# A change to a kernel

A Trainium2 kernel in raw Bass. Each change is traced through the code before it is run; then its result is given, and at the end why.

## The inputs

From the reference program:

~~~python
kernel_name = 'mk_xattn_seq_d4_seqx_r4_04d732'
~~~

The reference program's inputs, by name, type and shape:

~~~text
x: float32 [2, 512, 512]
ctx_2048: float32 [2, 1024, 512]
mask_Bx1xSxS2_ff0: float32 [2, 1, 512, 1024]
mask_BxS2_ik0: int32 [2, 1024]
L0_xattn_w_q: float32 [512, 512]
L0_xattn_w_k: float32 [512, 512]
L0_xattn_w_v: float32 [512, 512]
L0_xattn_w_o: float32 [512, 512]
L0_xattn_alpha: float32 []
L1_xattn_Wq: float32 [512, 512]
L1_xattn_bq: float32 [512]
L1_xattn_Wk: float32 [512, 128]
L1_xattn_bk: float32 [128]
L1_xattn_Wv: float32 [512, 128]
L1_xattn_bv: float32 [128]
L1_xattn_Wo: float32 [512, 512]
L1_xattn_bo: float32 [512]
L1_xattn_gamma: float32 [512]
L1_xattn_beta: float32 [512]
L2_xattn_ln1_scale: float32 [512]
L2_xattn_ln1_offset: float32 [512]
L2_xattn_wq1: float32 [512, 2048]
L2_xattn_bq1: float32 [2048]
L2_xattn_wk1: float32 [512, 2048]
L2_xattn_bk1: float32 [2048]
L2_xattn_wv1: float32 [512, 2048]
L2_xattn_bv1: float32 [2048]
L2_xattn_wo1: float32 [2048, 512]
L2_xattn_bo1: float32 [512]
L2_xattn_bias_k1: float32 [1, 1, 16, 128]
L2_xattn_bias_v1: float32 [1, 1, 16, 128]
L2_xattn_ln2_scale: float32 [512]
L2_xattn_ln2_offset: float32 [512]
L2_xattn_wq2: float32 [512, 2048]
L2_xattn_bq2: float32 [2048]
L2_xattn_wk2: float32 [512, 2048]
L2_xattn_bk2: float32 [2048]
L2_xattn_wv2: float32 [512, 2048]
L2_xattn_bv2: float32 [2048]
L2_xattn_wo2: float32 [2048, 512]
L2_xattn_bo2: float32 [512]
L2_xattn_bias_k2: float32 [1, 1, 16, 128]
L2_xattn_bias_v2: float32 [1, 1, 16, 128]
L2_xattn_ln_mlp_scale: float32 [512]
L2_xattn_ln_mlp_offset: float32 [512]
L2_xattn_w_fc1: float32 [512, 2048]
L2_xattn_b_fc1: float32 [2048]
L2_xattn_w_fc2: float32 [2048, 512]
L2_xattn_b_fc2: float32 [512]
L3_xattn_q_w: float32 [512, 512]
L3_xattn_q_b: float32 [512]
L3_xattn_kv_w: float32 [512, 1024]
L3_xattn_kv_b: float32 [1024]
L3_xattn_out_w: float32 [512, 512]
L3_xattn_out_b: float32 [512]
L3_xattn_postnorm_w: float32 [512]
L3_xattn_mlp_w1: float32 [512, 2048]
L3_xattn_mlp_b1: float32 [2048]
L3_xattn_mlp_w2: float32 [2048, 512]
L3_xattn_mlp_b2: float32 [512]
~~~

## The kernel

This version passes the check below. Parts that the changes do not touch are left out, as marked.

~~~python
from contextlib import ExitStack
import numpy as np
import concourse.bass as bass
from concourse import mybir
F32 = mybir.dt.float32
F32R = mybir.dt.float32r
I32 = mybir.dt.int32
ACT = mybir.ActivationFunctionType
ALU = mybir.AluOpType
AX = mybir.AxisListType
P = 128
B = 2
NQ = 512
NK = 1024
D = 512
KC = D // P
LT = NQ // P
ST = NK // P
F = 2048
BLOCKED = -3.0e38
AHEAD = 52 * 1024
ENGINES = 5
# ... lines 23 to 25 left out
class Slots:
    def __init__(self, sem, name, slots, jobs, mixed=False):
# ... lines 28 to 43 left out
        before = n - self.slots
# ... lines 45 to 49 left out
    def wait_free(self, eng, g, n, done=()):
        self._wait(eng, g, [self._free(n)] + [self._done(m) for m in done])
    def wait_done(self, eng, g, *done):
        self._wait(eng, g, [self._done(m) for m in done])
    def wait_full(self, eng, g, n):
        eng.wait_ge(self.full, g * self.jobs + (self.jobs + n + 1))
    def wait_full_before(self, eng, g, n):
        eng.wait_ge(self.full, g * self.jobs + (n + 1))
    def freed(self, n):
        return self.free[n % self.slots] if self.mixed else self.free[0]
def build(nc, t, out):
    ctx = ExitStack()
    sems = {}
    def sem(name):
        if name not in sems:
            sems[name] = ctx.enter_context(nc.semaphore(name))
        return sems[name]
    with ctx:
        uid = [0]
        def sb(stack, name, shape, dt=F32):
            uid[0] += 1
            return stack.enter_context(nc.sbuf_tensor(f"{name}_{uid[0]}", shape, dt))
        class Pair:
            def __init__(self, stack, name, shape):
                self.h = sb(stack, name + "_hi", shape, F32R)
                self.l = sb(stack, name + "_lo", shape, F32R)
            def __getitem__(self, key):
                return self.h[key], self.l[key]
# ... lines 78 to 82 left out
        def mm3(pe, o, a, b, start, stop):
            pe.matmul(o, a[0], b[0], start=start, stop=False, skip_group_check=True)
            pe.matmul(o, a[0], b[1], start=False, stop=False, skip_group_check=True)
            return pe.matmul(o, a[1], b[0], start=False, stop=stop, skip_group_check=True)
        def as_f32(ap):
            return ap.bitcast(F32)
        ps = ctx.enter_context(nc.psum_tensor("ps", [P, 8, 512], F32))
        S_BANK, T_BANK, R_BANK = 0, 4, 6
        ident = sb(ctx, "ident", [P, P])
        X = sb(ctx, "X", [P, LT, D])
        XT = Pair(ctx, "XT", [P, KC, NQ])
        CT = Pair(ctx, "CT", [P, KC, NK])
        ones_row = sb(ctx, "ones_row", [1, P], F32R)
        ones_32 = sb(ctx, "ones_32", [P, 32])
        ident_r = sb(ctx, "ident_r", [P, P], F32R)
        zero_col = sb(ctx, "zero_col", [P, 1])
        alpha = sb(ctx, "alpha", [P, 1])
        vec_rows = []
        at = {}
        n_rows = [0]
        def column(name, src):
            n, w = src.shape
            if n_rows[0] % P + n > P:
                n_rows[0] += P - n_rows[0] % P
            at[name] = n_rows[0]
            vec_rows.append((n_rows[0], n, 0, w, src))
            n_rows[0] += n
# ... lines 110 to 120 stand in the diff
        column("lns_m", chunked("L2_xattn_ln_mlp_scale"))
        column("lno_m", chunked("L2_xattn_ln_mlp_offset"))
        column("b1_2", chunked("L2_xattn_b_fc1"))
        column("b1_3", chunked("L3_xattn_mlp_b1"))
        column("qb_3", chunked("L3_xattn_q_b"))
        kvb = t["L3_xattn_kv_b"].rearrange("(c p two) -> two c p", p=P, two=2)
        column("kb_3", kvb[0])
        column("vb_3", kvb[1])
        column("pn_3", chunked("L3_xattn_postnorm_w"))
        for i in "12":
            column("bq_2" + i, chunked(f"L2_xattn_bq{i}"))
            column("bk_2" + i, chunked(f"L2_xattn_bk{i}"))
            column("xk_2" + i, t[f"L2_xattn_bias_k{i}"].rearrange("a b h k -> (a b h) k"))
            column("xv_2" + i, t[f"L2_xattn_bias_v{i}"].rearrange("a b h k -> (a b h) k"))
        n_vt = -(-n_rows[0] // P)
        cols = sb(ctx, "cols", [P, n_vt * P])
        s_vec = sem("vectors_loaded")
        s_const = sem("constants_made")
        s_pool = sem("pool_own")
        s_vt = sem("vectors_turned")
        s_cols = sem("columns_ready")
        TOUCHED[:] = [sem("touched")]
        signals = [0]
        stage_done = sem("stage_done")
        def new_barrier(engines=ENGINES):
            signals[0] += engines
            return signals[0]
        def barrier(eng, s, b):
            apart(eng)
            eng.drain().then_inc(stage_done, 1)
            eng.wait_ge(stage_done, b * signals[0] + s)
            apart(eng)
# ... lines 153 to 156 left out
        def add(sp, pool, pe, act, dve):
            stages.append({"sp": sp, "pool": pool, "pe": pe, "act": act, "dve": dve})
        class Turn:
# ... lines 160 to 179 left out
            def act(self, act, b):
                b = self.round_of(b)
                for n, (c, h) in enumerate(self.jobs):
# ... lines 183 to 185 left out
                    if self.scale is None:
                        act.activation(hi, bank, ACT.Copy).then_inc(self.hi, 1)
# ... lines 188 to 192 left out
            def dve(self, dve, b):
                b = self.round_of(b)
                for n, (c, h) in enumerate(self.jobs):
                    dve.wait_ge(self.hi, b * len(self.jobs) + n + 1)
                    src = ps[:, T_BANK + n % 2, :] if self.scale is None else self.tmp[:, n % 2, :]
# ... lines 198 to 268 left out
        def l0_sp(sp, b, s=bar):
# ... lines 270 to 415 left out
        def narrow(tag, acc, dh, rep, keys, scale, c_bq, c_bk, c_bv, w_q, w_k, w_v, w_o, bo, row_mask):
# ... lines 417 to 438 left out
            raw_q, raw_o = sb(own, tag + "_raw_q", [P, KC, P]), sb(own, tag + "_raw_o", [P, groups, D])
# ... lines 440 to 443 left out
            qs = sb(own, tag + "_qs", [P, NS, NQ], F32R)
            ks = sb(own, tag + "_ks", [P, n_ks, keys], F32R)
            sel_q, sel_k = Pair(own, tag + "_selq", [P, NS, P]), Pair(own, tag + "_selk", [kw, n_ks, P])
            k_ones = sb(own, tag + "_kones", [P, 1])
            nmx = sb(own, tag + "_nmx", [P, 2, LT, P], F32R)
            pt = sb(own, tag + "_pt", [P, 4, 4, NQ])
            if ones_in_v:
                rz = sb(own, tag + "_rz", [P, NQ])
                a32 = sb(own, tag + "_a32", [P, NQ])
# ... lines 453 to 456 left out
            madd = sb(own, tag + "_mask", [P, LT if row_mask else 1, keys])
# ... lines 458 to 534 left out
            pv_done = sem(tag + "_pv_done")
            rz_done, att_hi, att_done = (sem(tag + x) for x in ("_rz_done", "_att_hi", "_att_done"))
            loaded = {k: sem(f"{tag}_loaded_{k}") for k in ("kv", "q", "o", "b", "m")}
            split = {k: sem(f"{tag}_split_{k}") for k in ("kv", "q", "o")}
# ... lines 539 to 547 left out
                a32_done, zb_done = sem(tag + "_a32_done"), sem(tag + "_zb_done")
# ... lines 549 to 556 left out
                mask_ready = sem(tag + "_mask_ready")
# ... lines 558 to 561 left out
            O_BANK, Z_BANK = 4, 5
# ... lines 563 to 653 left out
            def pe_(pe, b):
# ... lines 655 to 665 left out
                with pe.Fori(0, C) as c:
                    g = b * C + c
                    for x in plan:
# ... lines 669 to 762 left out
                        elif x[0] == "zb":
                            pe.wait_ge(oz_free, g * groups + (x[1] + 2))
                            pe.wait_ge(rz_done, g * groups + (x[1] + 1))
                            pe.matmul(ps[:, Z_BANK, :], sum_rows[:, :], a32[:, :], start=True, stop=True,
                                      skip_group_check=True).then_inc(zb_done, 1)
# ... lines 768 to 795 left out
            def act_(act, b):
# ... lines 797 to 800 left out
                with act.Fori(0, C) as c:
                    g = b * C + c
                    for x in plan:
                        if x[0] == "k":
# ... lines 805 to 808 left out
                            act.activation(kd.h[:, x[1] * 512:(x[1] + 1) * 512], bank(x[-1])[0:kw, :], ACT.Identity,
                                           bias=cols[0:kw, bass.ds(c + c_bk, 1)])
                            act.activation(k32[:, x[1] * 512:(x[1] + 1) * 512], bank(x[-1])[0:kw, :], ACT.Identity,
                                           bias=cols[0:kw, bass.ds(c + c_bk, 1)]).then_inc(ring.freed(x[-1]), 1)
                        elif x[0] == "q":
                            ring.wait_full(act, g, x[-1])
                            apart(act)
                            act.activation(qd.h[:, :], bank(x[-1]), ACT.Identity,
                                           bias=cols[:, bass.ds(c + c_bq, 1)])
                            act.activation(q32, bank(x[-1]), ACT.Identity,
                                           bias=cols[:, bass.ds(c + c_bq, 1)]).then_inc(ring.freed(x[-1]), 1)
# ... lines 820 to 828 left out
                        elif x[0] == "ks":
                            _, u, h, m = x
                            ring.wait_full(act, g, m)
                            act.activation(ks[:, u, h * 512:(h + 1) * 512], bank(m), ACT.Identity,
                                           bias=k_ones[:, :]).then_inc(ring.freed(m), 1)
# ... lines 834 to 836 left out
                        elif x[0] == "st":
# ... lines 838 to 848 left out
                            bias = mcol[:, v:v + 1] if not row_mask and v < ST else zero_col[:, :]
                            act.activation(pt[:, t_ % 4, j, :], ps[:, j, :], ACT.Exp, bias=bias,
                                           scale=1.0).then_inc(tile.freed(m), 1)
                        elif x[0] == "oz":
# ... lines 853 to 859 left out
                            act.activation(att.h[:, grp, :], a32[:, :], ACT.Identity,
                                           bias=cols[:, bass.ds(c * groups + (c_bv + grp), 1)]).then_inc(att_hi, 1)
                barrier(act, done, b)
            def dve_(dve, b):
# ... lines 864 to 877 left out
                with dve.Fori(0, C) as c:
                    g = b * C + c
                    for x in plan:
# ... lines 881 to 888 left out
                        elif x[0] == "s":
# ... lines 890 to 894 left out
                            dve.tensor_tensor_reduce(
                                unused[:, m % s_slots, :].rearrange("p (h w) -> p h w", h=n_hf), ps[:, s0_:s0_ + n_hf, :],
                                madd[:, lt if row_mask else 0, :].rearrange("p (h w) -> p h w", h=n_hf),
                                1.0, BLOCKED, ALU.add, ALU.max, mx[:, r % 2, lt:lt + 1]).then_inc(score.freed(m), 1)
                            if lt == LT - 1:
# ... lines 900 to 906 left out
                                dve.tensor_scalar(nmx[:, i % 2, :, col], mx[:, r % 2, :], -1.0, None,
                                                  ALU.mult).then_inc(max_hi, 1)
                                dve.wait_ge(max_hi, g * heads + r + 1)
                                dve.scalar_tensor_tensor(out=nmx[:, i % 2, :, col + 1], in0=mx[:, r % 2, :], scalar=-1.0,
                                                         in1=as_f32(nmx[:, i % 2, :, col]), op0=ALU.mult,
                                                         op1=ALU.subtract).then_inc(max_done, 1)
                        elif x[0] == "add" and x[1] % ZG:
                            t_ = x[1]
                            for j in range(4):
                                tile.wait_done(dve, g, 4 * t_ + j)
                                if t_ % ZG == 1:
                                    if j == 0:
                                        dve.wait_ge(z_done, g * (T // ZG) + (t_ // ZG + 1))
                                    first = pt[:, (t_ - 1) % 4, j, :]
                                else:
                                    dve.wait_ge(added, g * 3 * T + (16 + adds_before(t_) - 7 + j))
                                    first = zt[:, j, :]
                                dve.tensor_tensor(zt[:, j, :], first, pt[:, t_ % 4, j, :], ALU.add).then_inc(added, 1)
                        elif x[0] == "st" and masked(4 * x[1] + x[2]):
                            m = 4 * x[1] + x[2]
                            tile.wait_full(dve, g, m)
                            dve.tensor_tensor(ps[:, x[2], :], ps[:, x[2], :], mt[:, x[1] % n_st, :],
                                              ALU.add).then_inc(mask_added, 1)
                        elif x[0] == "pv" and ones_in_v and x[1] % n_st == n_st - 1:
                            dve.wait_ge(pv_done, g * T + (x[1] + 5))
                            dve.tensor_copy(a32[:, :], ps[:, O_BANK, :]).then_inc(oz_free, 1)
                        elif x[0] == "oz":
# ... lines 934 to 936 left out
                            else:
                                dve.wait_ge(z_done, g * (T // ZG) + ((grp + 1) * (n_st // ZG) + 1))
                            dve.reciprocal(rz[:, :], ps[:, Z_BANK, :]).then_inc(rz_done, 1)
                            dve.wait_ge(rz_done, g * groups + grp + (2 if ones_in_v else 1))
                            if ones_in_v:
                                dve.tensor_tensor(a32[:, :], a32[:, :], rz[:, :], ALU.mult).then_inc(a32_done, 1)
                            else:
                                dve.tensor_tensor(a32[:, :], ps[:, O_BANK, :], rz[:, :], ALU.mult).then_inc(oz_free, 1)
                            dve.wait_ge(att_hi, g * groups + grp + 1)
                            dve.scalar_tensor_tensor(out=att.l[:, grp, :], in0=a32[:, :],
                                                     scalar=cols[:, bass.ds(c * groups + (c_bv + grp), 1)],
                                                     in1=as_f32(att.h[:, grp, :]), op0=ALU.add,
                                                     op1=ALU.subtract).then_inc(att_done, 1)
                        elif x[0] == "o":
                            _, lt, m = x
                            ring.wait_full(dve, g, m)
                            dve.tensor_tensor(acc[:, lt, :], bank(m), acc[:, lt, :], ALU.add).then_inc(ring.freed(m), 1)
                    dve.drain()
                dve.wait_ge(last_full, b + 1)
                for lt in range(LT):
                    dve.tensor_tensor(acc[:, lt, :], ps[:, lt, :], acc[:, lt, :], ALU.add)
# ... lines 958 to 963 stand in the diff
            H, C = 16, 8
            SC = float(1.0 / np.sqrt(np.float32(P)))
            W = {"k": t["L2_xattn_wk" + i_], "q": t["L2_xattn_wq" + i_], "v": t["L2_xattn_wv" + i_],
                 "o": t["L2_xattn_wo" + i_]}
            c_bq, c_bk, c_xk, c_xv = (at[n + "_2" + i_] for n in ("bq", "bk", "xk", "xv"))
            raw = sb(own, tag + "_raw", [P, 2, 1024])
            w = {k: Pair(own, f"{tag}_w{k}", [P, KC, 256] if k != "o" else [P, 2, D]) for k in "kqvo"}
            att = Pair(own, tag + "_att", [P, NQ])
            vrow = sb(own, tag + "_vrow", [P, 2, 256])
            crow = sb(own, tag + "_crow", [1, D])
            rz = sb(own, tag + "_rz", [P, 2, LT])
            kt, qt = Pair(own, tag + "_k", [P, 2, NK]), Pair(own, tag + "_q", [P, 2, NQ])
            vv = Pair(own, tag + "_v", [P, ST, 256])
            v32 = sb(own, tag + "_v32", [P, 2, 2, 256])
            prob = sb(own, tag + "_p", [P, 2, LT, NK])
            pt = Pair(own, tag + "_pt", [P, 4, NQ])
            cv = sb(own, tag + "_cv", [P, 256])
            xk_hl, xk_h0 = (sb(own, tag + n, [P, H, 2], F32R) for n in ("_xk_hl", "_xk_h0"))
            xv = Pair(own, tag + "_xv", [P, 2])
            xl = sb(own, tag + "_xl", [P, 2, LT])
            crow_p = Pair(own, tag + "_crowp", [1, D])
            mx, nm, z, ex, zx = (sb(own, tag + n, [P, 2, LT]) for n in ("_mx", "_nm", "_z", "_ex", "_zx"))
# ... lines 986 to 1000 left out
            for u in range(2):
                turned = 2
                if u == 1:
# ... lines 1004 to 1007 left out
                    turned = LT
# ... lines 1009 to 1016 left out
            turn = Slots(sem, tag + "_turn", 2, 2 * ST)
# ... lines 1018 to 1020 left out
            v_hi, v_done = sem(tag + "_v_hi"), sem(tag + "_v_done")
            own_d = sem(tag + "_dve_own")
            loaded = {k: sem(f"{tag}_loaded_{k}") for k in "kqvo"}
            rows_loaded, crow_loaded = sem(tag + "_rows_loaded"), sem(tag + "_crow_loaded")
            cv_done, xv_done, xk_done = (sem(tag + x) for x in ("_cv_done", "_xv_done", "_xk_done"))
            split = {k: sem(f"{tag}_split_{k}") for k in "kqvo"}
# ... lines 1027 to 1031 left out
            done = new_barrier()
# ... lines 1033 to 1039 left out
            def sp_(sp, b):
                bb = b * 2 + nth
                sp.dma_start(crow[:, :], t["L2_xattn_bo" + i_].unsqueeze(0)).then_inc(crow_loaded, 16)
                with sp.Fori(0, C) as c:
                    g = bb * C + c
                    for i, name in enumerate("kqvo"):
                        sp.wait_ge(split["vokq"[i]], g + (1 if i < 2 else 2))
                        sp.dma_start(raw_of(i, name), view(name)[c, :, :, :]).then_inc(loaded[name], 16)
                        if i == 1:
                            sp.wait_ge(cv_done, g + 1)
                            for r, src in enumerate((t["L2_xattn_bv" + i_].rearrange("(c n) -> c n", n=256),
                                                     t["L2_xattn_bias_v" + i_].rearrange("a b (c h) k -> (a b c) (h k)", h=2))):
                                sp.dma_start(vrow[:, r, :], src[c, :].unsqueeze(0).broadcast_to([P, 256])
                                             ).then_inc(rows_loaded, 16)
                barrier(sp, done, b)
            def pool_(pool, b):
                bb = b * 2 + nth
                for z_ in (att.h[:, :], att.l[:, :], w["o"].h[:, 1, :], w["o"].l[:, 1, :]):
                    pool.memset(as_f32(z_), 0.0)
                pool.memset(rz[:, 1, :], 0.0)
                pool.drain().then_inc(cleared, 1)
                with pool.Fori(0, C) as c:
                    g = bb * C + c
                    for i, name in enumerate("kqvo"):
                        pool.wait_ge(loaded[name], g * 16 + 16)
                        if name == "o":
                            ring.wait_full(pool, g, last_use[name])
                        else:
                            ring.wait_full_before(pool, g, last_use[name])
                        hi, lo = w[name][:, :, :]
                        apart(pool)
                        pool.tensor_copy(hi, raw_of(i, name))
                        pool.drain()
                        pool.tensor_tensor(lo, raw_of(i, name), as_f32(hi), ALU.subtract).then_inc(split[name], 1)
                barrier(pool, done, b)
            def pe_(pe, b):
# ... lines 1076 to 1315 left out
        def norm(tag, src, eps, c_scale, c_shift, rms=False, first=None):
# ... lines 1317 to 1330 left out
            done = new_barrier(3)
            def sp_(sp, b):
                if first:
                    for i in range(2):
                        sp.dma_start(gb[:, i, :], first[i].unsqueeze(0).broadcast_to([P, D])).then_inc(rows_ld, 16)
            def pool_(pool, b):
                pass
            def pe_(pe, b):
                pe.wait_ge(xn_done, b * norms[0] + (nth + 1))
                turn_n.pe(pe, b)
                barrier(pe, done, b)
            def act_(act, b):
                for r in range(rounds):
                    act.wait_ge(var_done, b * norms[1] + (round0 + r + 1))
                    act.activation(sd[:, :], ve[:, :], ACT.Sqrt).then_inc(sqrt_done, 1)
                turn_n.act(act, b)
                barrier(act, done, b)
            def dve_(dve, b):
# ... lines 1349 to 1387 left out
        def mlp(nth, func, w1, w2, c_b1, b2, last):
            tag = "mlp"
            own = ExitStack()
            C = F // P // 2
            raw1, raw2 = sb(own, tag + "_raw1", [P, 2, KC, P]), sb(own, tag + "_raw2", [P, 2, D])
            p1 = [Pair(own, f"{tag}_w1{i}", [P, KC, P]) for i in range(2)]
            brow = sb(own, tag + "_b2", [1, D])
# ... lines 1395 to 1408 left out
            done = new_barrier()
            def sp_(sp, b):
                bb = b * 2 + nth
                sp.dma_start(brow[:, :], b2.unsqueeze(0)).then_inc(b_ld, 16)
                with sp.Fori(0, C) as c:
                    g = bb * C + c
                    for i in range(2):
                        sp.wait_ge(sp1[i], g + 1)
                        sp.dma_start(raw1[:, i, :, :], w1.rearrange("(k p) (c n) -> c p k n", p=P, n=P)[c * 2 + i, :, :, :]
                                     ).then_inc(ld1[i], 16)
                        sp.wait_ge(sp2[i], g + 1)
                        sp.dma_start(raw2[:, i, :], w2.rearrange("(c p) n -> c p n", p=P)[c * 2 + i, :, :]
                                     ).then_inc(ld2[i], 16)
                if last:
                    sp.wait_ge(sum_done, bb + 1)
                    sp.dma_start(out[b, :, :].rearrange("(r p) d -> p r d", p=P), res[:, :, :]).then_inc(stored, 16)
                    sp.wait_ge(stored, b * 16 + 16)
                barrier(sp, done, b)
            def pool_(pool, b):
                bb = b * 2 + nth
                with pool.Fori(0, C) as c:
                    g = bb * C + c
                    for i in range(2):
                        pool.wait_ge(ld1[i], g * 16 + 16)
                        ring.wait_full_before(pool, g, i)
                        apart(pool)
                        pool.tensor_copy(p1[i].h[:, :, :], raw1[:, i, :, :])
                        pool.drain()
                        pool.tensor_tensor(p1[i].l[:, :, :], raw1[:, i, :, :], as_f32(p1[i].h[:, :, :]),
                                           ALU.subtract).then_inc(sp1[i], 1)
                barrier(pool, done, b)
            def pe_(pe, b):
                bb = b * 2 + nth
                pe.wait_ge(b_done, bb + 1)
                for lt in range(LT):
                    pe.matmul(ps[:, lt, :], ones_row[:, :], browp.h[:, :], start=True, stop=False, skip_group_check=True)
                    pe.matmul(ps[:, lt, :], ones_row[:, :], browp.l[:, :], start=False, stop=False,
                              skip_group_check=True)
                with pe.Fori(0, C) as c:
                    g = bb * C + c
                    for i in range(2):
                        pe.wait_ge(sp1[i], g + 2)
                        ring.wait_free(pe, g, i)
                        for k in range(KC):
                            j = mm3(pe, ps[:, R_BANK + i, :], p1[i][:, k, :], XT[:, k, :], k == 0, k == KC - 1)
                        j.then_inc(ring.full, 1)
                    for i in range(2):
                        pe.wait_ge(sp2[i], g + 2)
                        pe.wait_ge(hid_done, g * 2 + i + 1)
                        for lt in range(LT):
                            j = mm3(pe, ps[:, lt, :], gp[:, i, lt * P:(lt + 1) * P], p2[i][:, :], False, False)
                        j.then_inc(prod_done, 1)
                barrier(pe, done, b)
            def act_(act, b):
                bb = b * 2 + nth
                with act.Fori(0, C) as c:
                    g = bb * C + c
                    for i in range(2):
                        ring.wait_full(act, g, i)
                        act.wait_ge(prod_done, g * 2 + i + 1)
                        apart(act)
                        act.activation(g32[:, i, :], ps[:, R_BANK + i, :], func,
                                       bias=cols[:, bass.ds(c * 2 + (c_b1 + i), 1)]).then_inc(ring.freed(i), 1)
                barrier(act, done, b)
            def dve_(dve, b):
# ... lines 1474 to 1476 left out
                dve.drain()
                dve.tensor_tensor(browp.l[:, :], brow[:, :], as_f32(browp.h[:, :]), ALU.subtract).then_inc(b_done, 1)
                with dve.Fori(0, C) as c:
                    g = bb * C + c
                    for i in range(2):
# ... lines 1482 to 1485 left out
                        dve.tensor_tensor(p2[i].l[:, :], raw2[:, i, :], as_f32(p2[i].h[:, :]),
                                          ALU.subtract).then_inc(sp2[i], 1)
                    for i in range(2):
# ... lines 1489 to 1491 left out
                        dve.tensor_tensor(gp.l[:, i, :], g32[:, i, :], as_f32(gp.h[:, i, :]),
                                          ALU.subtract).then_inc(hid_done, 1)
                dve.wait_ge(prod_done, bb * (2 * C) + (2 * C + 2))
                for lt in range(LT):
                    dve.tensor_tensor(res[:, lt, :], ps[:, lt, :], X[:, lt, :], ALU.add)
                dve.drain().then_inc(sum_done, 1)
                barrier(dve, done, b)
            add(sp_, pool_, pe_, act_, dve_)
            own.close()
        turn_1 = Turn(X, XT)
        bar = new_barrier(3)
        def turn_stage(turner, s):
            def sp_(sp, b):
                pass
            def pool_(pool, b):
                pass
            def pe_(pe, b):
                turner.pe(pe, b)
                barrier(pe, s, b)
            def act_(act, b):
                turner.act(act, b)
                barrier(act, s, b)
            def dve_(dve, b):
                turner.dve(dve, b)
# ... lines 1516 to 1523 stand in the diff
        wide("2")
        norm("n3", X, 1e-5, at["lns_m"], at["lno_m"])
        mlp(0, ACT.Gelu, t["L2_xattn_w_fc1"], t["L2_xattn_w_fc2"], at["b1_2"], t["L2_xattn_b_fc2"], False)
        turn_3 = Turn(X, XT)
        turn_stage(turn_3, new_barrier(3))
        l3 = ExitStack()
        acc3 = sb(l3, "acc3", [P, LT, D])
        narrow("l3", acc3, 32, 1, NK + NQ, 1.0 / 32, at["qb_3"], at["kb_3"], at["vb_3"], t["L3_xattn_q_w"],
               t["L3_xattn_kv_w"], None, t["L3_xattn_out_w"], t["L3_xattn_out_b"], False)
        norm("n4", acc3, 1e-6, at["pn_3"], None, rms=True)
        mlp(1, ACT.Gelu_apprx_tanh, t["L3_xattn_mlp_w1"], t["L3_xattn_mlp_w2"], at["b1_3"], t["L3_xattn_mlp_b2"], True)
        l3.close()
        pre = ExitStack()
        vec = sb(pre, "vec", [P, n_vt, P])
        pre.close()
        vec_clear = sem("vec_clear")
        def before_sp(sp):
            sp.wait_ge(vec_clear, 1)
            for r0_, n_, c_, w_, src in vec_rows:
                sp.dma_start(vec[r0_ % P:r0_ % P + n_, r0_ // P, c_:c_ + w_], src,
                             allow_slow_non_contiguous=src.ap[-1][0] != 1).then_inc(s_vec, 16)
            sp.dma_start(alpha[:, :], t["L0_xattn_alpha"].unsqueeze(0).broadcast_to([P, 1])).then_inc(s_vec, 16)
        def before_pool(pool):
            pool.memset(vec[:, :, :], 0.0).then_inc(vec_clear, 1)
            pool.memset(ident[:, :], 0.0).then_inc(s_pool, 1)
# ... lines 1549 to 1553 left out
            pool.memset(as_f32(ones_row[:, :]), 1.0).then_inc(s_const, 1)
        def before_pe(pe):
            for ring_ in {r.full.name: r for r in credits}.values():
                ring_.credit(pe)
            for s in {s.name: s for s in extra_credits}.values():
                pe.sem_inc(s, 1)
            for s, n in deep_credits.values():
                pe.sem_inc(s, n)
            pe.wait_ge(s_const, 4)
            pe.wait_ge(s_vec, 16 * (len(vec_rows) + 1))
# ... lines 1564 to 1566 left out
        def before_dve(dve):
            dve.wait_ge(s_vt, 1)
            dve.tensor_copy(ident_r[:, :], ident[:, :]).then_inc(s_cols, 1)
            dve.tensor_copy(cols[:, :], ps[:, 0, 0:n_vt * P]).then_inc(s_cols, 1)
        block = ctx.enter_context(nc.Block())
        def all_stages(eng, name):
            eng.wait_ge(s_cols, 2)
# ... lines 1574 to 1608 left out
~~~

## The check

Each version is built for the chip and then run in the instruction-level simulator with its race detector on. The run must end, and the outputs must be finite and agree with the reference within bounds. A version can fail by a data race, a semaphore race, a deadlock, NaN or inf, wrong values, a read of memory that it has not written, or a refusal by the build. The simulator fills memory that was never written with NaN and refuses most reads of bytes that still belong to an earlier tile.

## Change 1, to the kernel above

~~~diff
--- before.py
+++ after.py
@@ -110,11 +110,13 @@
         def chunked(name, w=P):
             return t[name].rearrange("(c p) -> c p", p=w)
         column("bq_1", chunked("L1_xattn_bq"))
-        column("bk_1", chunked("L1_xattn_bk", 32))
+        column("bk_1", chunked("L1_xattn_bk"))
         at["bv_1"] = n_rows[0]
-        for rep in range(4):
-            vec_rows.append((n_rows[0], 8, rep * 32, 16, t["L1_xattn_bv"].rearrange("(g d) -> g d", g=8)))
-        n_rows[0] += 8
+        for half in range(2):
+            for rep in range(4):
+                vec_rows.append((n_rows[0], 4, half * 64 + rep * 16, 16,
+                                 t["L1_xattn_bv"].rearrange("(c h d) -> h c d", c=4, h=2)[half]))
+        n_rows[0] += 4
         for i in "12":
             column("lns_" + i, chunked(f"L2_xattn_ln{i}_scale"))
             column("lno_" + i, chunked(f"L2_xattn_ln{i}_offset"))
@@ -958,6 +960,359 @@
                 barrier(dve, done, b)
             add(sp_, pool_, pe_, act_, dve_)
             own.close()
+        def grouped():
+            tag = "g"
+            own = ExitStack()
+            C, HEADS, DH, KV = 4, 8, 16, 8
+            U = 5
+            STEPS = C * 32
+            TAIL = 16
+            LAG_E, LAG_T, LAG_PV = 1, 3, 8
+            KQ = 2 + C
+            w_q, w_k, w_v, w_o = (t["L1_xattn_W" + x] for x in "qkvo")
+            c_bq, c_bk, c_bv = at["bq_1"], at["bk_1"], at["bv_1"]
+            mask = sb(own, tag + "_mask", [P, LT, NK])
+            units = sb(own, tag + "_units", [P, U, NK])
+            first = ExitStack()
+            kd, vt = Pair(first, tag + "_k", [P, NK]), sb(first, tag + "_vt", [P, NK])
+            raw_k, raw_v = (sb(first, tag + "_raw_" + x, [P, KC, P]) for x in "kv")
+            wk, wv = (Pair(first, tag + "_w" + x, [P, KC, P]) for x in "kv")
+            first.close()
+            turned = sb(own, tag + "_turned", [P, 2, ST, NQ])
+            parts = sb(own, tag + "_parts", [P, 4, NQ])
+            qs = sb(own, tag + "_qs", [P, 2, 4, NQ], F32R)
+            ks = sb(own, tag + "_ks", [P, C, NK], F32R)
+            vd = sb(own, tag + "_vd", [P, ST, KV, 48])
+            qd = Pair(own, tag + "_q", [P, NQ])
+            wq, wo = Pair(own, tag + "_wq", [P, KC, P]), Pair(own, tag + "_wo", [P, D])
+            raw_q, raw_o = sb(own, tag + "_raw_q", [P, KC, P]), sb(own, tag + "_raw_o", [P, D])
+            rzx, rzb = sb(own, tag + "_rzx", [P, LT, P]), sb(own, tag + "_rzb", [P, NQ])
+            a32, att = sb(own, tag + "_a32", [P, NQ]), Pair(own, tag + "_att", [P, NQ])
+            brow = sb(own, tag + "_bo", [P, D])
+            nmx = sb(own, tag + "_nmx", [P, U])
+            z, rz = sb(own, tag + "_z", [P, 2, LT, HEADS]), sb(own, tag + "_rz", [P, LT, HEADS])
+            fold = sb(own, tag + "_fold", [P, 32])
+            bq_s = sb(own, tag + "_bqs", [P, C])
+            loaded = {k: sem(f"{tag}_loaded_{k}") for k in ("kv", "q", "o", "b", "m")}
+            split = {k: sem(f"{tag}_split_{k}") for k in ("kv", "q", "o")}
+            mask_ready, made = sem(tag + "_mask_ready"), sem(tag + "_constants_made")
+            pre_full, kq_hi, kq_done, v_done = (sem(tag + x) for x in ("_pre_full", "_kq_hi", "_kq_done", "_v_done"))
+            ks_ready, qs_ready = sem(tag + "_ks_ready"), sem(tag + "_qs_ready")
+            s_full, s_free = sem(tag + "_scores_full"), sem(tag + "_scores_free")
+            e_done = sem(tag + "_exp_done")
+            t_full = [sem(f"{tag}_turn_full{i}") for i in range(2)]
+            t_free = [sem(f"{tag}_turn_free{i}") for i in range(2)]
+            pv_done, o_free = sem(tag + "_pv_done"), sem(tag + "_o_free")
+            ring_full, ring_free = sem(tag + "_ring_full"), sem(tag + "_ring_free")
+            rz_done, rzx_done, rzb_done = (sem(tag + x) for x in ("_rz_done", "_rzx_done", "_rzb_done"))
+            a32_done, att_hi, att_done = (sem(tag + x) for x in ("_a32_done", "_att_hi", "_att_done"))
+            done = new_barrier()
+            O_BANK, W_BANK = 6, 7
+            ring = ps[:, W_BANK, :]
+            ring_at, ring_in = {}, {q: [] for q in range(STEPS + TAIL)}
+            n_ring = 0
+            ring_at["q", 0] = n_ring
+            n_ring += 1
+            for c in range(C + 1):
+                todo = []
+                if c:
+                    todo += [(4, ("rzb", c - 1)), (7, ("fold", c - 1))] + [(10 + lt, ("o", c - 1, lt)) for lt in range(LT)]
+                if c + 1 < C:
+                    todo.append((19, ("q", c + 1)))
+                for at_, x in todo:
+                    ring_at[x] = n_ring
+                    ring_in[c * 32 + at_].append(x)
+                    n_ring += 1
+            def upto(eng, s, n):
+                if n > 0:
+                    eng.wait_ge(s, n)
+            def ring_turn(pe, b, x):
+                upto(pe, ring_free, b * n_ring + ring_at[x])
+            def ring_wait(eng, b, x):
+                eng.wait_ge(ring_full, b * n_ring + ring_at[x] + 1)
+            def sp_(sp, b):
+                sp.dma_start(raw_k[:, :, :], w_k.rearrange("(k p) n -> p k n", p=P)).then_inc(loaded["kv"], 16)
+                sp.dma_start(raw_v[:, :, :], w_v.rearrange("(k p) n -> p k n", p=P)).then_inc(loaded["kv"], 16)
+                for c in range(C):
+                    g = b * C + c
+                    upto(sp, split["q"], g)
+                    sp.dma_start(raw_q[:, :, :], w_q.rearrange("(k p) (c n) -> c p k n", p=P, n=P)[c, :, :, :]
+                                 ).then_inc(loaded["q"], 16)
+                    if c == 0:
+                        sp.dma_start(mask[:, :, :], t["mask_Bx1xSxS2_ff0"][b, 0, :, :].rearrange("(r p) s -> p r s", p=P)
+                                     ).then_inc(loaded["m"], 16)
+                        sp.dma_start(brow[:, :], t["L1_xattn_bo"].unsqueeze(0).broadcast_to([P, D])
+                                     ).then_inc(loaded["b"], 16)
+                    upto(sp, split["o"], g)
+                    sp.dma_start(raw_o[:, :], w_o.rearrange("(c p) n -> c p n", p=P)[c, :, :]).then_inc(loaded["o"], 16)
+                barrier(sp, done, b)
+            def split_q(pool, b, c):
+                pool.wait_ge(loaded["q"], (b * C + c) * 16 + 16)
+                pool.tensor_scalar(raw_q[:, :, :], raw_q[:, :, :], 0.25, None, ALU.mult)
+                pool.drain()
+                pool.tensor_copy(wq.h[:, :, :], raw_q[:, :, :])
+                pool.drain()
+                pool.tensor_tensor(wq.l[:, :, :], raw_q[:, :, :], as_f32(wq.h[:, :, :]), ALU.subtract).then_inc(split["q"], 1)
+            def pool_(pool, b):
+                pool.memset(vd[:, :, :, :], 0.0)
+                pool.memset(fold[:, :], 0.0)
+                pool.drain()
+                for j in range(4):
+                    pool.tensor_tensor(fold[:, :], fold[:, :], ident[:, 32 * j:32 * j + 32], ALU.add)
+                    pool.drain()
+                pool.tensor_scalar(bq_s[:, :], cols[:, c_bq:c_bq + C], 0.25, None, ALU.mult)
+                pool.drain().then_inc(made, 1)
+                pool.wait_ge(loaded["kv"], b * 32 + 32)
+                for w, raw in ((wk, raw_k), (wv, raw_v)):
+                    pool.tensor_copy(w.h[:, :, :], raw[:, :, :])
+                    pool.drain()
+                    pool.tensor_tensor(w.l[:, :, :], raw[:, :, :], as_f32(w.h[:, :, :]), ALU.subtract).then_inc(split["kv"], 1)
+                split_q(pool, b, 0)
+                pool.wait_ge(kq_done, b * KQ + 2)
+                for kv in range(KV):
+                    for blk, src in enumerate((kd.h, kd.l, kd.h)):
+                        at_ = 64 * (kv % 2) + DH * blk
+                        pool.dma_start(ks[at_:at_ + DH, kv // 2, :], src[kv * DH:(kv + 1) * DH, :]
+                                       ).then_inc(ks_ready, 16)
+                for c in range(C):
+                    g = b * C + c
+                    pool.wait_ge(kq_done, b * KQ + c + 3)
+                    for u in range(HEADS):
+                        for blk, src in enumerate((qd.h, qd.h, qd.l)):
+                            at_ = 64 * (u // 4) + DH * blk
+                            pool.dma_start(qs[at_:at_ + DH, c % 2, u % 4, :], src[u * DH:(u + 1) * DH, :]
+                                           ).then_inc(qs_ready, 16)
+                    if c == 0:
+                        pool.wait_ge(loaded["m"], b * 16 + 16)
+                        for lt in range(LT):
+                            pool.tensor_scalar(mask[:, lt, :], mask[:, lt, :], -1.0e38, None,
+                                               ALU.max).then_inc(mask_ready, 1)
+                    if c + 1 < C:
+                        ring_wait(pool, b, ("q", c))
+                        split_q(pool, b, c + 1)
+                    if c:
+                        pool.wait_ge(rz_done, g)
+                        pool.tensor_copy(rzx[:, :, :].rearrange("p l (u d) -> p (l u) d", d=DH),
+                                         rz[:, :, :].rearrange("p l u -> p (l u)").unsqueeze(2).broadcast_to(
+                                             [P, LT * HEADS, DH])).then_inc(rzx_done, 1)
+                        ring_wait(pool, b, ("o", c - 1, LT - 1))
+                    pool.wait_ge(loaded["o"], g * 16 + 16)
+                    pool.tensor_copy(wo.h[:, :], raw_o[:, :])
+                    pool.drain()
+                    pool.tensor_tensor(wo.l[:, :], raw_o[:, :], as_f32(wo.h[:, :]), ALU.subtract).then_inc(split["o"], 1)
+                pool.wait_ge(rz_done, b * C + C)
+                pool.tensor_copy(rzx[:, :, :].rearrange("p l (u d) -> p (l u) d", d=DH),
+                                 rz[:, :, :].rearrange("p l u -> p (l u)").unsqueeze(2).broadcast_to(
+                                     [P, LT * HEADS, DH])).then_inc(rzx_done, 1)
+                barrier(pool, done, b)
+            def pe_q(pe, b, c, ks_of):
+                for k in ks_of:
+                    i = mm3(pe, ring, wq[:, k, :], XT[:, k, :], k == 0, k == KC - 1)
+                if k == KC - 1:
+                    i.then_inc(ring_full, 1)
+            def pe_(pe, b):
+                for n, w in ((0, wk), (1, wv)):
+                    pe.wait_ge(split["kv"], b * 2 + n + 1)
+                    for h in range(2):
+                        for k in range(KC):
+                            i = mm3(pe, ps[:, 2 * n + h, :], w[:, k, :], CT[:, k, h * 512:(h + 1) * 512],
+                                    k == 0, k == KC - 1)
+                        i.then_inc(pre_full, 1)
+                pe.wait_ge(split["q"], b * C + 1)
+                ring_turn(pe, b, ("q", 0))
+                pe_q(pe, b, 0, range(KC))
+                for h in range(2):
+                    pe.wait_ge(v_done, b * 4 + h + 1)
+                    for q in range(4):
+                        i = pe.transpose(ps[:, T_BANK + h, q * P:(q + 1) * P],
+                                         vt[:, (4 * h + q) * P:(4 * h + q + 1) * P], ident[:, :])
+                    i.then_inc(pre_full, 1)
+                pe.wait_ge(kq_done, b * KQ + 2)
+                pe.wait_ge(v_done, b * 4 + 4)
+                pe.wait_ge(made, b + 1)
+                for q in range(STEPS + TAIL):
+                    c = q // 32
+                    if q < STEPS:
+                        n, i_, u = b * STEPS + q, q % 4, q % 32 // 4
+                        if q == 0:
+                            pe.wait_ge(ks_ready, (b + 1) * KV * 3 * 16)
+                        if q % 32 == 0:
+                            pe.wait_ge(qs_ready, (b * C + c + 1) * HEADS * 3 * 16)
+                        upto(pe, s_free, n - 1)
+                        p0 = 64 * (u // 4)
+                        for h in range(2):
+                            i = pe.matmul(ps[:, 2 * (q % 2) + h, :],
+                                          qs[p0:p0 + 3 * DH, c % 2, u % 4, i_ * P:(i_ + 1) * P],
+                                          ks[p0:p0 + 3 * DH, c, h * 512:(h + 1) * 512],
+                                          start=True, stop=True, skip_group_check=True)
+                        i.then_inc(s_full, 1)
+                    k = q - LAG_T
+                    if 0 <= k < STEPS:
+                        n = b * STEPS + k
+                        pe.wait_ge(e_done, n + 1)
+                        for h in range(2):
+                            upto(pe, t_free[h], n)
+                            for v in range(4):
+                                i = pe.transpose(ps[:, T_BANK + h, v * P:(v + 1) * P],
+                                                 units[:, k % U, (4 * h + v) * P:(4 * h + v + 1) * P], ident[:, :])
+                            i.then_inc(t_full[h], 1)
+                    hd, h = divmod(q - LAG_PV, 4)
+                    if 0 <= hd < C * HEADS and h < 2:
+                        pair = b * (C * 4) + hd // 2
+                        pe.wait_ge(t_free[h], b * STEPS + 4 * hd + 4)
+                        if hd % 2 == 0 and h == 0:
+                            upto(pe, o_free, pair)
+                        for j in range(4):
+                            v, kv = 4 * h + j, hd // 4
+                            lhs = vd[:, v, kv, 16:48] if hd % 2 == 0 else vd[:, v, kv, 0:32]
+                            i = pe.matmul(ps[32 * j:32 * j + 32, O_BANK, :], lhs, turned[:, hd % 2, v, :],
+                                          start=hd % 2 == 0 and h == 0, stop=hd % 2 == 1 and h == 1,
+                                          skip_group_check=True)
+                        i.then_inc(pv_done, 1)
+                    if q % 32 in (16, 17, 18) and c + 1 < C:
+                        if q % 32 == 16:
+                            pe.wait_ge(split["q"], b * C + c + 2)
+                            ring_turn(pe, b, ("q", c + 1))
+                        pe_q(pe, b, c + 1, (q % 32 - 16,))
+                    for x in ring_in[q]:
+                        if x[0] == "q":
+                            pe_q(pe, b, c, (3,))
+                            continue
+                        g = b * C + x[1]
+                        ring_turn(pe, b, x)
+                        if x[0] == "rzb":
+                            pe.wait_ge(rzx_done, g + 1)
+                            for lt in range(LT):
+                                i = pe.transpose(ring[:, lt * P:(lt + 1) * P], rzx[:, lt, :], ident[:, :])
+                        elif x[0] == "fold":
+                            pe.wait_ge(o_free, (g + 1) * 4)
+                            for p_ in range(4):
+                                i = pe.matmul(ring[32 * p_:32 * p_ + 32, :], fold[:, :], parts[:, p_, :],
+                                              start=True, stop=True, skip_group_check=True)
+                        else:
+                            lt = x[2]
+                            if lt == 0:
+                                pe.wait_ge(att_done, g + 1)
+                                pe.wait_ge(split["o"], g + 1)
+                            i = mm3(pe, ring, att[:, lt * P:(lt + 1) * P], wo[:, :], True, True)
+                        i.then_inc(ring_full, 1)
+                barrier(pe, done, b)
+            def act_q(act, b, c):
+                ring_wait(act, b, ("q", c))
+                act.activation(qd.h[:, :], ring, ACT.Identity, bias=bq_s[:, c:c + 1]).then_inc(kq_hi, 1)
+            def act_(act, b):
+                act.wait_ge(made, b + 1)
+                for h in range(2):
+                    act.wait_ge(pre_full, b * 6 + h + 1)
+                    act.activation(kd.h[:, h * 512:(h + 1) * 512], ps[:, h, :], ACT.Identity,
+                                   bias=cols[:, c_bk:c_bk + 1]).then_inc(kq_hi, 1)
+                for h in range(2):
+                    act.wait_ge(pre_full, b * 6 + h + 3)
+                    act.activation(vt[:, h * 512:(h + 1) * 512], ps[:, 2 + h, :], ACT.Copy).then_inc(v_done, 1)
+                act_q(act, b, 0)
+                for h in range(2):
+                    act.wait_ge(pre_full, b * 6 + h + 5)
+                    act.activation(vd[:, 4 * h:4 * h + 4, :, 16:32],
+                                   ps[:, T_BANK + h, :].rearrange("p (q w d) -> p q w d", q=4, d=DH),
+                                   ACT.Copy).then_inc(v_done, 1)
+                act.wait_ge(ks_ready, (b + 1) * KV * 3 * 16)
+                for q in range(STEPS + TAIL):
+                    c = q // 32
+                    k = q - LAG_E
+                    if 0 <= k < STEPS:
+                        n = b * STEPS + k
+                        act.wait_ge(s_free, n + 1)
+                        u, lt = k % 32 // 4, k % 4
+                        act.activation(units[:, k % U, :], units[:, k % U, :], ACT.Exp, bias=nmx[:, k % U:k % U + 1],
+                                       scale=-1.0, accum_out=z[:, k // 32 % 2, lt, u:u + 1]).then_inc(e_done, 1)
+                    k = q - LAG_T
+                    if 0 <= k < STEPS:
+                        n = b * STEPS + k
+                        hd = k // 4
+                        upto(act, pv_done, 2 * (b * C * HEADS + hd - 2) + 1)
+                        act.wait_ge(t_full[0], n + 1)
+                        act.activation(turned[:, hd % 2, 0:4, k % 4 * P:(k % 4 + 1) * P],
+                                       ps[:, T_BANK, :].rearrange("p (v n) -> p v n", v=4),
+                                       ACT.Copy).then_inc(t_free[0], 1)
+                    if q >= LAG_PV + 6 and (q - LAG_PV - 6) % 8 == 0 and (q - LAG_PV - 6) // 8 < C * 4:
+                        pair = (q - LAG_PV - 6) // 8
+                        act.wait_ge(pv_done, 4 * (b * C * 4 + pair + 1))
+                        if pair >= 4 and pair % 4 == 0:
+                            ring_wait(act, b, ("fold", pair // 4 - 1))
+                        act.activation(parts[:, pair % 4, :], ps[:, O_BANK, :], ACT.Copy).then_inc(o_free, 1)
+                    for x in ring_in[q]:
+                        if x[0] == "q":
+                            act_q(act, b, x[1])
+                        elif x[0] == "rzb":
+                            ring_wait(act, b, x)
+                            act.activation(rzb[:, :], ring, ACT.Copy).then_inc(rzb_done, 1)
+                            act.sem_inc(ring_free, 1)
+                        elif x[0] == "fold":
+                            act.wait_ge(a32_done, b * C + x[1] + 1)
+                            act.activation(att.h[:, :], a32[:, :], ACT.Identity,
+                                           bias=cols[:, c_bv + x[1]:c_bv + x[1] + 1]).then_inc(att_hi, 1)
+                barrier(act, done, b)
+            def dve_q(dve, b, c):
+                dve.wait_ge(kq_hi, b * KQ + c + 3)
+                dve.scalar_tensor_tensor(out=qd.l[:, :], in0=ring, scalar=bq_s[:, c:c + 1], in1=as_f32(qd.h[:, :]),
+                                         op0=ALU.add, op1=ALU.subtract).then_inc(kq_done, 1)
+                dve.sem_inc(ring_free, 1)
+            def dve_(dve, b):
+                for h in range(2):
+                    dve.wait_ge(kq_hi, b * KQ + h + 1)
+                    dve.scalar_tensor_tensor(out=kd.l[:, h * 512:(h + 1) * 512], in0=ps[:, h, :],
+                                             scalar=cols[:, c_bk:c_bk + 1], in1=as_f32(kd.h[:, h * 512:(h + 1) * 512]),
+                                             op0=ALU.add, op1=ALU.subtract).then_inc(kq_done, 1)
+                dve_q(dve, b, 0)
+                dve.wait_ge(loaded["b"], b * 16 + 16)
+                for lt in range(LT):
+                    dve.tensor_tensor(X[:, lt, :], X[:, lt, :], brow[:, :], ALU.add)
+                dve.drain()
+                for q in range(STEPS + TAIL):
+                    c = q // 32
+                    if q < STEPS:
+                        n = b * STEPS + q
+                        dve.wait_ge(s_full, n + 1)
+                        upto(dve, t_full[1], n - U + 1)
+                        if q < LT:
+                            dve.wait_ge(mask_ready, b * LT + q + 1)
+                        dve.tensor_tensor_reduce(units[:, q % U, :].rearrange("p (h w) -> p h w", h=2),
+                                                 ps[:, 2 * (q % 2):2 * (q % 2) + 2, :],
+                                                 mask[:, q % 4, :].rearrange("p (h w) -> p h w", h=2),
+                                                 -1.0, 3.0e38, ALU.add, ALU.min,
+                                                 nmx[:, q % U:q % U + 1]).then_inc(s_free, 1)
+                    k = q - LAG_T
+                    if 0 <= k < STEPS:
+                        n = b * STEPS + k
+                        hd = k // 4
+                        upto(dve, pv_done, 2 * (b * C * HEADS + hd - 2) + 2)
+                        dve.wait_ge(t_full[1], n + 1)
+                        dve.tensor_copy(turned[:, hd % 2, 4:8, k % 4 * P:(k % 4 + 1) * P],
+                                        ps[:, T_BANK + 1, :].rearrange("p (v n) -> p v n", v=4)).then_inc(t_free[1], 1)
+                    if c and q % 32 == 2:
+                        dve.wait_ge(e_done, b * STEPS + c * 32)
+                        upto(dve, rzx_done, b * C + c - 1)
+                        dve.reciprocal(rz[:, :, :], z[:, (c - 1) % 2, :, :]).then_inc(rz_done, 1)
+                    for x in ring_in[q]:
+                        if x[0] == "q":
+                            dve_q(dve, b, x[1])
+                        elif x[0] == "fold":
+                            g = b * C + x[1]
+                            ring_wait(dve, b, x)
+                            dve.wait_ge(rzb_done, g + 1)
+                            dve.tensor_tensor(a32[:, :], ring, rzb[:, :], ALU.mult).then_inc(a32_done, 1)
+                            dve.sem_inc(ring_free, 1)
+                            dve.wait_ge(att_hi, g + 1)
+                            dve.scalar_tensor_tensor(out=att.l[:, :], in0=a32[:, :],
+                                                     scalar=cols[:, c_bv + x[1]:c_bv + x[1] + 1],
+                                                     in1=as_f32(att.h[:, :]), op0=ALU.add,
+                                                     op1=ALU.subtract).then_inc(att_done, 1)
+                        elif x[0] == "o":
+                            ring_wait(dve, b, x)
+                            dve.tensor_tensor(X[:, x[2], :], ring, X[:, x[2], :], ALU.add).then_inc(ring_free, 1)
+                barrier(dve, done, b)
+            add(sp_, pool_, pe_, act_, dve_)
+            own.close()
         def wide(i_):
             tag, nth = "w", int(i_) - 1
             own = ExitStack()
@@ -1516,8 +1871,7 @@
                 barrier(dve, s, b)
             add(sp_, pool_, pe_, act_, dve_)
         turn_stage(turn_1, bar)
-        narrow("l1", X, 16, 4, NK, 0.25, at["bq_1"], at["bk_1"], at["bv_1"], t["L1_xattn_Wq"], t["L1_xattn_Wk"],
-               t["L1_xattn_Wv"], t["L1_xattn_Wo"], t["L1_xattn_bo"], True)
+        grouped()
         norm("n1", X, 1e-5, at["lns_1"], at["lno_1"], first=(t["L1_xattn_gamma"], t["L1_xattn_beta"], 1e-6))
         wide("1")
         norm("n2", X, 1e-5, at["lns_2"], at["lno_2"])
~~~

### Trace

1. The hunks in order.
 - Vectors: `bk_1` becomes one row of 128. `bv_1` becomes 4 rows, filled by 8 DMAs of [4,16].
 - `grouped()` is new. It adds SBUF tiles, PSUM banks 0-3 (scores), 4-5 (turns), 6 (PV) and 7 (ring), about 30 semaphores, five engine bodies and a 5-engine `done`.
 - The call `narrow("l1", ...)` becomes `grouped()`.

2. Vectors. bq takes rows 0-3, bk row 4, bv rows 5-8. Entry (half, rep) fills columns `half * 64 + rep * 16` with bv of kv head 2c+half. In group c, head u uses kv 2c+u//4 at rows 16u, so column `c_bv + c` matches. The count wait uses `len(vec_rows)`, so it follows the list.

3. Space in bytes.
 - Own: 16384 mask, 20480 units, 32768 turned, 8192 parts, 16384 qs, 16384 ks, 12288 vd, 4096 each for qd, wq, wo and att, 2048 each for raw_q, raw_o, rzx, rzb, a32 and brow, about 600 small. Total about 152150.
 - Printed globals: X 8192, XT 16384, CT 32768, ident, ident_r and ones_row 1536, ones_32 128, cols 1024, columns 64. Total 60096.
 - The sum is about 212250 against about 212800 (about 208 KiB). It fits by some 600 bytes; unseen global tiles cannot be counted.

4. The overlay. `first` (24 KiB) is closed, then `turned` (32 KiB) covers it. Could `turned` be written while kd is still read? ACT passes `act.wait_ge(ks_ready, (b + 1) * KV * 3 * 16)`, all 24 DMAs, before its loop. DVE first writes at k=0 after `t_full[1]` 1, issued by PE after its own ks_ready wait at q=0. vt was consumed before pre_full 6, and wk/wv before that on the same PE. Closed. The next batch reloads raw_k after the 5-engine barrier.

5. Scores. Rows 0-47 or 64-111 hold (qh,qh,ql) against (kh,kl,kh); rows 48-63 are neither written nor read. The F32R copies go from Pool, the queue that may cast according to the Trainium skill's DMA page. `qs_ready` is cumulative: could group c+1's DMAs meet the wait for c? Pool issues them after kq_done for c+1, which needs PE steps 16-19 of c, behind PE's wait. Closed.

6. Score banks and units. At q=2 PE waits s_free 1, so bank pair 0 has been read. At q=127 it waits 126. DVE at q=5 waits t_full[1] 1, so slot 0's transposes are over; nmx slot 0 was read by the Exp before those. First bank use: q=0 follows kq_done 2, q=1 follows v_done 4.

7. Softmax. `-1.0, 3.0e38, ALU.add, ALU.min` stores -(s+mask) and its minimum, -max. Exp with scale -1 and bias nmx gives exp(s-max). The mask is clamped at -1e38, so the negation stays finite. The old call had the same operand form with 1.0 and max. z's half c%2 is rewritten at k=32c, after a DVE reduce queued behind the reciprocal of c-2.

8. Turns and PV. PE at k waits t_free[h] = n. Head hd's PV at q=4hd+8 and +9 waits t_free 4hd+4. `turned` for hd waits pv_done of hd-2: 2(hd-2)+1 or +2. PV starts once per 32-partition quadrant; a `start` clears one bank × quadrant per the Trainium skill's PSUM page, and each j owns a different one. `16:48` puts V in columns 0-15 and zeros in 16-31; `0:32` does the reverse. `fold` sums the four quadrants. Rows become 16u+d, which matches rzx.

9. parts. Pair p ends at PE q=8p+13, ACT copies at q=8p+14, and the next pair begins at PE q=8p+16 behind `o_free`. Pair 4 at q=46 waits for fold 0, issued at q=39.

10. The ring. `act.sem_inc(ring_free, 1)` and `dve.sem_inc(ring_free, 1)` follow their reads without being attached. The Trainium skill's PSUM page says a sequencer increment may precede the engine's completion. Can PE overwrite bank 7 during the read?
 - After rzb comes fold, which also waits `o_free, (g + 1) * 4`. For c=0 that copy is at ACT q=38, behind rzb at q=36 in ACT's FIFO, so its completion covers the read.
 - After ("q",0) comes ("q",1) at PE step 16. PE passed qs_ready at q=0, whose DMAs followed kq_done, attached to DVE's read. For a later q, the next qs_ready wait at q%32==0 precedes rzb at 4.
 - After fold comes o, which waits att_done, issued on DVE behind the a32 read.
 Each case closes through another semaphore.

11. Ring counts. Per batch 4 q, 4 rzb, 4 fold and 16 o make 28 uses; frees are 4+4+4+16 = 28. Uses are serial, so increments from two engines stay ordered behind `ring_full`. The last o is at q=141, below 144.

12. Deadlock. PE q needs s_free q-1 (DVE step q-2), e_done q-2 (ACT step q-2) and t_free[1] q-3 (DVE step q-1, which needs PE step q-1). Pool iteration 1 waits for rz_done 1 (DVE q=34), then o(0,3) (PE q=45); PE q=48 needs only split q 3, done earlier in that iteration. `split["o"]` 1 comes from iteration 0. No cycle appears.

13. Tail buffers. att.h is rewritten after the next a32_done, behind PE's o reads. DVE's att.l waits att_hi, itself after a32_done. X's earlier write completes before ring_free lets PE refill. wo waits ring_full of the last o.

14. Neighbouring stages. SP and Pool skip the turn stage's 3-engine barrier and may load early. The turn works on X, XT and bank 4; grouped's early writes are its own tiles. L0's own barrier is partly left out.

15. `if n > 0` in `upto` needs b to be a Python number. The stage loop is left out, and no printed line shows b to be a register.

16. Weighing. No printed line gives a fault. The riskiest new access is ACT's rzb read of bank 7, with its unattached `sem_inc`; it is closed by `pe.wait_ge(o_free, (g + 1) * 4)`. Tight space and the unseen batch loop are the remaining doubts. The forecast is that it passes.

Verdict before the run: it passes the check (chance of passing: 69 in 100).

### Result

The version passed the check. It also gave the right result on a Trainium2 chip.

## Why change 1 passed

A near version deadlocked:

~~~text
DeadlockException: Deadlock detected!
simulate(): machine quiescent with 9 timeline(s) still parked — deadlock:
  Core 0: PE waits for PL, PL waits for DVE, DVE waits for PE.
  The program has branches, so an instruction said to be still to come may never run.
  Core 0: PE is stuck at I-2790 (EventSemaphore, just before kernel.py:1146): g_qs_ready (Sem154) is 384 and must be >= 768. PL I-711 (DMACopy, kernel.py:1054) would add 16, but comes 5 instructions after I-704, where PL is stuck; 167 more instructions would add to it.
[cut]
~~~

From that version to this one (the hunks that bear on the fault; one other is left out):

~~~diff
--- before.py
+++ after.py
@@ -1068,27 +1068,27 @@
                     pool.drain()
                     pool.tensor_tensor(w.l[:, :, :], raw[:, :, :], as_f32(w.h[:, :, :]), ALU.subtract).then_inc(split["kv"], 1)
+                split_q(pool, b, 0)
+                pool.wait_ge(kq_done, b * KQ + 2)
+                for kv in range(KV):
+                    for blk, src in enumerate((kd.h, kd.l, kd.h)):
+                        at_ = 64 * (kv % 2) + DH * blk
+                        pool.dma_start(ks[at_:at_ + DH, kv // 2, :], src[kv * DH:(kv + 1) * DH, :]
+                                       ).then_inc(ks_ready, 16)
                 for c in range(C):
                     g = b * C + c
-                    pool.wait_ge(loaded["q"], g * 16 + 16)
-                    if c:
-                        ring_wait(pool, b, ("q", c - 1))
-                    pool.tensor_scalar(raw_q[:, :, :], raw_q[:, :, :], 0.25, None, ALU.mult)
-                    pool.drain()
-                    pool.tensor_copy(wq.h[:, :, :], raw_q[:, :, :])
-                    pool.drain()
-                    pool.tensor_tensor(wq.l[:, :, :], raw_q[:, :, :], as_f32(wq.h[:, :, :]),
-                                       ALU.subtract).then_inc(split["q"], 1)
+                    pool.wait_ge(kq_done, b * KQ + c + 3)
+                    for u in range(HEADS):
+                        for blk, src in enumerate((qd.h, qd.h, qd.l)):
+                            at_ = 64 * (u // 4) + DH * blk
+                            pool.dma_start(qs[at_:at_ + DH, c % 2, u % 4, :], src[u * DH:(u + 1) * DH, :]
+                                           ).then_inc(qs_ready, 16)
                     if c == 0:
-                        pool.wait_ge(kq_done, b * KQ + 2)
-                        for kv in range(KV):
-                            for blk, src in enumerate((kd.h, kd.l, kd.h)):
-                                at_ = 64 * (kv % 2) + DH * blk
-                                pool.dma_start(ks[at_:at_ + DH, kv // 2, :], src[kv * DH:(kv + 1) * DH, :]
-                                               ).then_inc(ks_ready, 16)
-                        spread_q(pool, b, 0)
                         pool.wait_ge(loaded["m"], b * 16 + 16)
                         for lt in range(LT):
                             pool.tensor_scalar(mask[:, lt, :], mask[:, lt, :], -1.0e38, None,
                                                ALU.max).then_inc(mask_ready, 1)
+                    if c + 1 < C:
+                        ring_wait(pool, b, ("q", c))
+                        split_q(pool, b, c + 1)
                     if c:
                         pool.wait_ge(rz_done, g)
@@ -1101,6 +1101,4 @@
                     pool.drain()
                     pool.tensor_tensor(wo.l[:, :], raw_o[:, :], as_f32(wo.h[:, :]), ALU.subtract).then_inc(split["o"], 1)
-                    if c:
-                        spread_q(pool, b, c)
                 pool.wait_ge(rz_done, b * C + C)
                 pool.tensor_copy(rzx[:, :, :].rearrange("p l (u d) -> p (l u) d", d=DH),
~~~

The place most easily broken is Pool's order inside iteration `c`. PE opens each group with `pe.wait_ge(qs_ready, (b * C + c + 1) * HEADS * 3 * 16)`. At q=32 that is 768, and group 0's 24 copies give 24 × 16 = 384.

In the near version group 1's copies stood last, in `spread_q(pool, b, c)`, behind `pool.wait_ge(rz_done, g)`. DVE gives the first `rz_done` at q=34, after its `s_full` wait of 33 at q=32. PE gives that 33rd increment only after its `qs_ready` wait. This is the message's cycle: PE waits for Pool, Pool for DVE, DVE for PE. The message gives 384 against 768. It does not print I-704's text; that it is the `rz_done` wait is likely.

In the passing version the copies open the iteration, behind `pool.wait_ge(kq_done, b * KQ + c + 3)`. For c=1 DVE meets that at q=19. The wait is reachable because `split_q(pool, b, c + 1)` now runs in iteration c, before its `rz_done` wait, so PE's q=16 wait for `split["q"]` is met.

The deciding rule comes from the code and the message: an engine's stream stops at an unmet wait, so increments placed later cannot arrive.

The trace in hindsight. The forecast was right. Step 12 decided it, tracing `rz_done` to DVE q=34 and `split["q"]` 3 to an earlier place. It never set the q=32 `qs_ready` wait against Pool's order; step 5 touched that wait only for early increments, so the central risk was closed in part.

Step 14 is false in "bank 4": the code has `T_BANK + n % 2`, banks 4 and 5.

Steps 3, 14 and 15 lean on left-out lines. The build settles the space doubt. The near message's 1 + 167 = 168 pending increments equal 72 for batch 0 plus 96 for batch 1, so both batches likely stand unrolled, which answers step 15. The chip gave the right result; step 10's ring argument is supported by the code, not by that run alone.

To carry over. When one engine both feeds the next group and finishes the previous one, check that the feeding increments come before any wait whose producer needs the next group to have started.
